# A change to a kernel

A Trainium2 kernel in raw Bass. Each change is traced through the code before it is run; then its result is given, and at the end why.

## The inputs

The reference program's inputs, by name, type and shape:

~~~text
x: float32 [32, 128, 128]
itok_B_34_63: int32 [32]
fside_Bx16xSxS_0: float32 [32, 16, 128, 128]
itok_B_6_14: int32 [32]
mask_Bx1xSxS_bk0: bool [32, 1, 128, 128]
L0_cond_W_ada: float32 [128, 256]
L0_cond_b_ada: float32 [256]
L0_cond_Wq: float32 [128, 128]
L0_cond_bq: float32 [128]
L0_cond_Wk: float32 [128, 128]
L0_cond_bk: float32 [128]
L0_cond_Wv: float32 [128, 128]
L0_cond_bv: float32 [128]
L0_cond_Wo: float32 [128, 128]
L0_cond_bo: float32 [128]
L0_cond_W1: float32 [128, 512]
L0_cond_b1: float32 [512]
L0_cond_W2: float32 [512, 128]
L0_cond_b2: float32 [128]
L0_cond_g2: float32 [128]
L0_cond_beta2: float32 [128]
L1_cond_ln_g: float32 [128]
L1_cond_ln_b: float32 [128]
L1_cond_subj_emb: float32 [32, 64]
L1_cond_hyp_w1: float32 [64, 128]
L1_cond_hyp_b1: float32 [128]
L1_cond_hyp_w2: float32 [128, 128]
L1_cond_hyp_b2: float32 [128]
L1_cond_sty_w1: float32 [128, 64]
L1_cond_sty_b1: float32 [64]
L1_cond_sty_w2: float32 [64, 256]
L1_cond_sty_b2: float32 [256]
L1_cond_router_w: float32 [128, 8]
L1_cond_exp_w1: float32 [8, 128, 512]
L1_cond_exp_b1: float32 [8, 512]
L1_cond_exp_w2: float32 [8, 512, 128]
L1_cond_exp_b2: float32 [8, 128]
~~~

## The kernel

This version passes the check below. Parts that the changes do not touch are left out, as marked.

~~~python
from contextlib import ExitStack
import numpy as np
import concourse.bass as bass
from concourse import mybir
ALU = mybir.AluOpType
ACT = mybir.ActivationFunctionType
AX = mybir.AxisListType
F32 = mybir.dt.float32
BF16 = mybir.dt.bfloat16
I32 = mybir.dt.int32
U32 = mybir.dt.uint32
U8 = mybir.dt.uint8
P = 128
NB = 32
# ... lines 15 to 17 left out
E = 8
TOPK = 2
# ... lines 20 to 25 left out
MASKED = -3.0e38
# ... lines 27 to 29 left out
ROW = 138
DEST, GATE = 136, 137
TOKENS = NB * P
REGION = TOKENS + P
MAX_TILES = TOPK * TOKENS // P + E - 1
TILES = -(-MAX_TILES // 4) * 4
NOWHERE = 4 * TOPK * TOKENS
EPS, EPS_T = 1e-5, 1e-8
# ... lines 38 to 41 left out
class At:
    def __init__(self, unit, i, c, count=None):
        self.unit, self.i, self.c = unit, i, c
        self.count = count or (NB if unit == 4 else NB // 2)
# ... lines 46 to 48 left out
    def ring(self, r):
        return self.c % r
    def turn(self, r):
        return self.i * (self.unit // r) + self.c // r
    def __bool__(self):
        return not isinstance(self.i, int) or 0 <= self.v < self.count
# ... lines 55 to 59 left out
    def batch(self, lag):
        return At(4, self.i, self.b - lag)
    def pair(self, ahead):
        return At(2, self.i, (self.b + ahead) // 2)
def wait(eng, sem, value):
    if not isinstance(value, int) or value > 0:
        eng.wait_ge(sem, value)
def wait_first(eng, *options):
    for exists, sem, value in options:
        if exists:
            wait(eng, sem, value)
            return
# ... lines 72 to 78 stand in the diff
        if after and s in after:
            after[s]()
    with eng.Fori(LOOP_FROM, LOOP_TO) as i:
        for b in range(4):
            slot(Slot(i, b))
    for s in range(4 * LOOP_TO, LAST_SLOT + 1):
# ... lines 85 to 93 left out
def build(nc, a, out, phases=3):
    ctx = ExitStack()
    with ctx:
# ... lines 97 to 102 left out
        y_scr = nc.dram_tensor("y_scr", (TOPK * TOKENS + P, P), F32, kind="Internal").ap()
        ident = sb("ident", [P, P])
        ident_b = sb("ident_b", [P, P], BF16)
        before = sb("before", [P, P], BF16)
        ones_b = sb("ones_b", [P, P], BF16)
        m_half = sb("m_half", [P, 4])
        iota_e = sb("iota_e", [P, E])
        iota_p = sb("iota_p", [P, 1])
        dest_tab = sb("dest_tab", [P, NB, TOPK])
# ... lines 112 to 176 left out
        row = sb("row", [P, 4, TOPK, ROW])
        stat_f = sb("stat_f", [P, 2, 6])
        stat_2, stat_3, stat_t = (sb(n, [P, 6]) for n in ("stat_2", "stat_3", "stat_t"))
        mv_f = sb("mv_f", [P, 2, 2, 2])
        mv_2, mv_3, mv_t = (sb(n, [P, 2, 2]) for n in ("mv_2", "mv_3", "mv_t"))
# ... lines 182 to 184 left out
        top8 = sb("top8", [P, 8])
        ix8 = sb("ix8", [P, 8], U32)
        ix_f = sb("ix_f", [P, TOPK])
        gate = sb("gate", [P, 4])
        hot = sb("hot", [P, 2, TOPK, E])
        hot_b = sb("hot_b", [P, E], BF16)
        count = sb("count", [P, E])
        pos = sb("pos", [P, E])
        pick = sb("pick", [P, TOPK, E])
        slot_f = sb("slot_f", [P, TOPK])
        slot_i = sb("slot_i", [P, 4, TOPK], I32)
        def res(n):
            return resid[:, bass.ds(n.v, 1), :].rearrange("p o d -> p (o d)")
# ... lines 198 to 202 left out
        m0, m1, m2 = bank("m0"), bank("m1"), bank("m2")
# ... lines 204 to 212 left out
        (p_xt, p_xb, p_qk, p_v, p_s, p_t, p_pv, p_den, p_ct, p_wo, p_n2, p_up, p_dn, p_zt, p_rr, p_pos) = (
            sem(n) for n in ("p_xt", "p_xb", "p_qk", "p_v", "p_s", "p_t", "p_pv", "p_den", "p_ct", "p_wo", "p_n2",
                             "p_up", "p_dn", "p_zt", "p_rr", "p_pos"))
        (a_xt, a_qk, a_exp, a_c, a_ct, a_h2, a_tanh, a_ht, a_rr, a_gate, a_hf, a_mask,
         a_part) = (
            sem(n) for n in ("a_xt", "a_qk", "a_exp", "a_c", "a_ct", "a_h2", "a_tanh", "a_ht", "a_rr", "a_gate", "a_hf",
                             "a_mask", "a_part"))
        (v_statf, v_xn, v_xb, v_v, v_part, v_s, v_ctx, v_x2, v_n2, v_u, v_gelu, v_x3, v_z, v_statt,
         v_hf, v_route, v_pos) = (
            sem(n) for n in ("v_statf", "v_xn", "v_xb", "v_v", "v_part", "v_s", "v_ctx", "v_x2", "v_n2",
                             "v_u", "v_gelu", "v_x3", "v_z", "v_statt", "v_hf", "v_route", "v_pos"))
        v_gates = sem("v_gates")
        v_mv, v_posc, v_hf3, v_rt = sem("v_mv"), sem("v_posc"), sem("v_hf3"), sem("v_rt")
        (g_rf, g_r2, g_r3, g_rt, g_sub, g_b2) = (sem(n) for n in ("g_rf", "g_r2", "g_r3", "g_rt", "g_sub", "g_b2"))
        g_rows = [sem(f"g_rows{r}") for r in range(4)]
# ... lines 228 to 244 left out
        def _(sp):
            def load(dst, src, sem_):
                sp.dma_start(dst, src).then_inc(sem_, 16)
            load(ints[:], a["ints"].rearrange("(o k) b -> o k b", o=1).broadcast_to((P, 2, NB)), c_loaded)
# ... lines 249 to 252 left out
            load(rows_bc[:], a["rows"].rearrange("(o k) d -> o k d", o=1).broadcast_to((P, 3, P)), w_loaded)
# ... lines 254 to 259 left out
            def load_x(j):
                wait(sp, v_xn, 2 * (j.v - 1))
                settle(sp, j)
                sp.dma_start(x_in[:, j.ring(2)], a["x"][bass.ds(j.v * 2, 2)].rearrange("b t d -> t b d")).then_inc(
                    x_loaded[j.ring(2)], 16)
            def load_mask(j):
                wait(sp, a_mask, j.v - 1)
                settle(sp, j)
                sp.dma_start(mask_u8[:, j.ring(2)], a["mask"][bass.ds(j.v * 2, 2)].rearrange("b q k -> q b k")).then_inc(
                    mask_loaded[j.ring(2)], 16)
            def load_bias(n):
                wait(sp, p_t, 4 * (n.v - 3))
                settle(sp, n)
                for h0 in (0, 8):
                    sp.dma_start(score[:, n.ring(4), h0:h0 + 8],
                                 a["bias"][bass.ds(n.v, 1), h0:h0 + 8].rearrange("o h q k -> q (o h) k")).then_inc(
                        bias_loaded[n.ring(4)], 16)
            def store_parts(j):
                if not isinstance(j.v, int) or j.v >= 2:
                    sp.wait_ge(stack_loaded[j.ring(2)], 16 * 12 * (j.turn(2)))
                settle(sp, j)
                sp.wait_ge(v_part, 4 * (j.v + 1))
                settle(sp, j)
# ... lines 283 to 285 left out
            def load_stack(j):
                r = j.ring(2)
                sp.wait_ge(parts_stored, 32 * (j.v + 1))
                settle(sp, j)
                wait(sp, p_s, 8 * (j.v - 1))
                settle(sp, j)
                base = r * 6 * PART
                for hh in range(2):
                    for s0, n_sl in ((0, 3), (3, 3), (6, 2)):
                        rows = slice(64 * hh + HD * s0, 64 * hh + HD * (s0 + n_sl))
                        q_src = bass.AP(tensor=part_scr.tensor, offset=base + Q_PART[s0] * PART + hh * 64 * 2 * P,
                                        ap=[[0, n_sl], [8 * 2 * P, HD], [1, 8 * 2 * P]])
                        k_src = bass.AP(tensor=part_scr.tensor, offset=base + 3 * PART + hh * 64 * 2 * P,
# ... lines 299 to 304 left out
            def load_experts():
# ... lines 306 to 310 left out
                sp.dma_start(w_e[:, :, X_B2:EXPERT],
                             a["exp_b2"].rearrange("(o e) n -> o e n", o=1).broadcast_to((P, E, P))).then_inc(e_loaded, 16)
# ... lines 313 to 330 left out
            for e in range(PADS_SP, E):
                first = sp.value_load(pad_i[0:1, e:e + 1], min_val=0, max_val=E * REGION - P)
                sp.dma_start(rows_scr[bass.ds(first, P), :], zero_row[:, :]).then_inc(z_rows_sp, 16)
            for r in range(4):
                sp.wait_ge(g_rows[r], 32 * NB // 4)
# ... lines 336 to 339 left out
            def load_rows(n):
                wait(sp, mp_t, n.v - 3)
                settle(sp, n)
                wait(sp, mv_meta, n.v - 3)
                settle(sp, n)
                first = sp.value_load(tab[0:1, 1, bass.ds(n.v, 1)], min_val=0, max_val=E * REGION - P)
                sp.dma_start(rows_in[:, n.ring(4)], rows_scr[bass.ds(first, P), :]).then_inc(rows_loaded[n.ring(4)], 16)
# ... lines 347 to 354 left out
            for c in range(4):
                for k in range(TOPK):
# ... lines 357 to 365 left out
        def _(pool):
# ... lines 367 to 373 left out
            step(nc.gpsimd.memset(ones_b[:], 1.0), 4)
            step(nc.gpsimd.affine_select(out=before[:], in_=ones_b[:], compare_op=ALU.is_gt, fill=0.0, base=0,
                                         pattern=[[1, P]], channel_multiplier=-1), 5)
            step(nc.gpsimd.memset(m_half[:], -0.5), 6)
            step(nc.gpsimd.iota(iota_e[:], pattern=[[1, E]], base=0, channel_multiplier=0,
# ... lines 379 to 381 left out
            step(nc.gpsimd.iota(dest_tab[:], pattern=[[P, NB], [TOKENS, TOPK]], base=0, channel_multiplier=1,
                                allow_small_or_imprecise_dtypes=True), 9)
            step(nc.gpsimd.iota(count[:], pattern=[[REGION, E]], base=0, channel_multiplier=0,
# ... lines 385 to 389 left out
            step(nc.gpsimd.memset(zero_row[:, DEST:DEST + 1], float(NOWHERE)), 14)
            def sub(n, half):
                pool.wait_ge(v_s, 4 * n.v + 2 * half + 2)
                h0 = 8 * half
                sl = score[:, n.ring(4), h0:h0 + 8, :]
                nc.gpsimd.tensor_tensor(sl, sl, top[:, n.ring(2), h0:h0 + 8].unsqueeze(2).broadcast_to((P, 8, P)),
                                        ALU.subtract).then_inc(g_sub, 1)
            def slot(s):
                n = s.batch(3)
                if n:
                    pool.wait_ge(v_x2, 4 * n.v + 4)
                    nc.gpsimd.tensor_tensor(rs_2[:, n.ring(2):n.ring(2) + 1], mv_2[:, n.ring(2), 1:2], m_half[:, 0:1],
                                            ALU.pow).then_inc(g_r2, 1)
                if s.batch(1):
                    sub(s.batch(1), 1)
                if n:
                    wait(pool, v_x3, 4 * (n.v - 1) + 1)
                    nc.gpsimd.tensor_tensor(x_2b[:], res(n), b2_bc, ALU.add).then_inc(g_b2, 1)
                n = s.batch(4)
                if n:
# ... lines 410 to 416 stand in the diff
                    settle(pool, n)
                    for k in range(TOPK):
# ... lines 419 to 426 stand in the diff
                    nc.gpsimd.tensor_tensor(rs_t[:, n.ring(2):n.ring(2) + 1], mv_t[:, n.ring(2), 1:2], m_half[:, 0:1],
                                            ALU.pow).then_inc(g_rt, 1)
                if not s.odd and s.pair(6):
                    j = s.pair(6)
                    pool.wait_ge(v_statf, 4 * j.v + 4)
                    nc.gpsimd.tensor_tensor(rs_f[:, j.ring(2)], mv_f[:, j.ring(2), :, 1], m_half[:, 0:2],
# ... lines 433 to 443 left out
            for k in range(8):
                step(nc.gpsimd.memset(bass.AP(tensor=v_pad, offset=k * 8 * VW + HD,
# ... lines 446 to 448 left out
            for e in range(PADS_POOL):
                nc.gpsimd.indirect_dma_start(rows_scr[:, :], bass.IndirectOffsetOnAxis(ap=pad_i[:, e:e + 1], axis=0),
                                             zero_row[:, :], None).then_inc(z_rows, 16)
            def tile_slot(s):
                n = s.tile(3)
                if n:
                    pool.wait_ge(ma_y, n.v + 1)
                    settle(pool, n)
                    nc.gpsimd.indirect_dma_start(
                        y_scr[:, :], bass.IndirectOffsetOnAxis(ap=dest_i[:, n.ring(4):n.ring(4) + 1], axis=0),
                        y_g[:, n.ring(4)], None, bounds_check=TOPK * TOKENS - 1,
# ... lines 460 to 462 left out
        def _(act):
# ... lines 464 to 470 left out
            once(nc.scalar.activation(shift[:], m1[:, 0:NB], ACT.Identity, bias=cols[:, C_BADA_H:C_BADA_H + 1]))
# ... lines 472 to 492 left out
            def slot(s):
# ... lines 494 to 499 left out
                if n:
                    act.wait_ge(p_rr, n.v + 1)
                    wait(act, g_rows[n.ring(4)], 32 * n.turn(4))
                    nc.scalar.activation(row[:, n.ring(4), :, 0:P + E],
                                         m0[:, 0:P + E].unsqueeze(1).broadcast_to((P, TOPK, P + E)),
                                         ACT.Copy).then_inc(a_rr, 1)
# ... lines 506 to 508 left out
                if not s.odd and s.pair(4):
# ... lines 510 to 514 left out
                    for b in range(2):
                        nc.scalar.activation(x_t[:, j.ring(2), b * P:(b + 1) * P], m0[:, b * P:(b + 1) * P],
                                             ACT.Identity, bias=shift[:, bass.ds(j.v * 2 + b, 1)],
                                             scale=scale1[:, bass.ds(j.v * 2 + b, 1)]).then_inc(a_xt, 1)
                if s.odd and s.pair(3):
# ... lines 520 to 523 left out
                    nc.scalar.activation(qk_f[:, 0:2 * P], m0[:, 0:2 * P], ACT.Identity,
                                         bias=cols[:, C_BQ:C_BQ + 1], scale=float(HD) ** -0.5).then_inc(a_qk, 1)
# ... lines 526 to 531 left out
                if n:
                    act.wait_ge(p_n2, n.v + 1)
                    wait(act, p_up, n.v)
                    nc.scalar.activation(h_2[:], m2[:, 0:P], ACT.Identity, bias=cols[:, C_BETA2:C_BETA2 + 1],
                                         scale=cols[:, C_G2:C_G2 + 1]).then_inc(a_h2, 1)
                if p:
                    exps(p, 1)
                n = s.batch(2)
                if n:
# ... lines 541 to 546 stand in the diff
                    wait(act, v_gelu, n.v)
                    nc.scalar.activation(up_t[:], m2[:, :].rearrange("p (c t) -> p c t", c=NCH), ACT.Tanh,
                                         scale=0.851).then_inc(a_tanh, 1)
                n = s.batch(5)
                if n:
                    act.wait_ge(v_hf, n.v + 1)
                    wait(act, p_rr, n.v)
                    nc.scalar.activation(h_f[:], h_t[:, n.ring(2)], ACT.Identity, bias=coef[:, 2:3],
                                         scale=coef[:, 0:1]).then_inc(a_hf, 1)
                if p:
                    exps(p, 2)
                n = s.batch(4)
                if n:
# ... lines 560 to 569 stand in the diff
                    wait(act, p_s, 8 * (j.v - 1))
                    nc.scalar.activation(mask_b[:, j.ring(2)], mask_u8[:, j.ring(2)], ACT.Copy,
                                         scale=MASKED).then_inc(a_mask, 1)
                if p:
                    exps(p, 3)
            all_slots(act, slot, {-3: style_1, -2: style_2, -1: style_3, 0: style_4, 1: style_5})
            act.wait_ge(t_tab, 2)
            for e in range(PADS_POOL, PADS_SP):
                first = act.value_load(pad_i[0:1, e:e + 1], min_val=0, max_val=E * REGION - P)
                act.dma_start(rows_scr[bass.ds(first, P), :], zero_row[:, :]).then_inc(z_rows_act, 16)
            act.wait_ge(t_tab, TAB_STEPS)
            def tile_slot(s):
# ... lines 582 to 595 left out
                if n:
                    act.wait_ge(mv_y, n.v + 1)
                    wait(act, y_out[n.ring(4)], 16 * n.turn(4))
                    nc.scalar.activation(y_g[:, n.ring(4)], y_b[:, n.ring(2)], ACT.Copy,
                                         scale=gate_m[:, n.ring(4):n.ring(4) + 1]).then_inc(ma_y, 1)
            all_tiles(act, tile_slot)
        @block.vector
        def _(dve):
# ... lines 604 to 608 left out
            def stats_f(j, between=()):
                r = j.ring(2)
                dve.wait_ge(x_loaded[r], 16 * (j.turn(2) + 1))
                settle(dve, j)
# ... lines 613 to 615 left out
                settle(dve, j)
# ... lines 617 to 622 left out
                nc.vector.tensor_scalar(mv_f[:, r, :, 1], mv_f[:, r, :, 1], EPS, None, ALU.add).then_inc(v_statf, 2)
# ... lines 624 to 627 left out
            once(nc.vector.tensor_scalar(pre[:, 0], pre[:, 0], 0.01, 4000.0, ALU.mult, ALU.mult))
            once(nc.vector.tensor_scalar(pre[:, 1], pre[:, 0], cols[:, C_FREQ:C_FREQ + 1], None, ALU.mult))
# ... lines 630 to 634 left out
            once(nc.vector.tensor_scalar(pre[:, 2], pre[:, 1], 1.0 / two_pi, cols[:, C_PHASE:C_PHASE + 1],
                                         ALU.mult, ALU.add))
            once(nc.vector.tensor_scalar(pre[:, 2], pre[:, 2], magic, magic, ALU.add, ALU.subtract))
            once(nc.vector.scalar_tensor_tensor(pre[:, 3], pre[:, 2], -c1, pre[:, 1], ALU.mult, ALU.add))
            once(nc.vector.scalar_tensor_tensor(pre[:, 4], pre[:, 2], -c2, pre[:, 3], ALU.mult, ALU.add))
            once(nc.vector.scalar_tensor_tensor(pre[:, 3], pre[:, 2], -c3, pre[:, 4], ALU.mult, ALU.add))
            dve.wait_ge(pre_dve, 8)
            nc.vector.tensor_scalar(pre[:, 2], cols[:, C_PHASE:C_PHASE + 1].broadcast_to((P, NB)), two_pi, None,
                                    ALU.mult).then_inc(dve_const, 1)
            dve.wait_ge(dve_const, 1)
            nc.vector.tensor_tensor(pre[:, 4], pre[:, 3], pre[:, 2], ALU.add).then_inc(dve_const, 1)
# ... lines 646 to 649 left out
            once(nc.vector.tensor_scalar(scale1[:], m0[:, 0:NB], cols[:, C_BADA_S:C_BADA_S + 1], 1.0,
                                         ALU.add, ALU.add))
            once(nc.vector.tensor_scalar(cols[:, C_BQ:C_BQ + 1], cols[:, C_BQ:C_BQ + 1], float(HD) ** -0.5, None,
                                         ALU.mult))
            once(nc.vector.tensor_scalar(pre[0:NB, 2], ints[0:NB, 1], iota_p[0:NB, 0:1], None, ALU.is_equal))
# ... lines 655 to 662 left out
            def style_4():
                dve.wait_ge(pre_pe, 7)
                style(nc.vector.tensor_scalar(gamma[:, :, 0], t_ps[0][:, 0:NB], cols[:, C_SB2G:C_SB2G + 1], None,
                                              ALU.add))
                style(nc.vector.tensor_scalar(pre[:, 0], gamma[:, :, 0], -1.0, None, ALU.mult))
                style(nc.vector.tensor_tensor(pre[:, 1], pre[:, 0], gamma[:, :, 0], ALU.min))
            def style_5():
                dve.wait_ge(pre_act, 9)
                style(nc.vector.scalar_tensor_tensor(gamma[:, :, 0], gamma[:, :, 0], 0.0, pre[:, 11],
                                                     ALU.max, ALU.add))
                style(nc.vector.tensor_scalar(gamma[:, :, 0], gamma[:, :, 0], EPS_T, None, ALU.add))
                style(nc.vector.tensor_scalar(gamma[:, :, 1], gamma[:, :, 0], -1.0, None, ALU.mult))
            def norm_f(j):
# ... lines 676 to 678 left out
                for b in range(2):
                    nc.vector.tensor_scalar(x_n[:, b], x_in[:, r, b], mv_f[:, r, b, 0:1], rs_f[:, r, b:b + 1],
                                            ALU.subtract, ALU.mult).then_inc(v_xn, 1)
            def scores(n, c, *between):
                between = list(between) + [None] * (4 - len(between))
                if n:
                    if c == 0:
                        dve.wait_ge(bias_loaded[n.ring(4)], 32 * (n.turn(4) + 1))
                        wait(dve, g_sub, 2 * (n.v - 1))
                    dve.wait_ge(p_s, 4 * n.v + c + 1)
                    settle(dve, n)
                for k, step in enumerate(between):
                    if n:
                        h = 4 * c + k
                        ins = nc.vector.tensor_tensor_reduce(
                            score[:, n.ring(4), h, :], s_ps[c % 2][:, k * P:(k + 1) * P], score[:, n.ring(4), h, :],
                            1.0, -3.4e38, ALU.add, ALU.max, top[:, n.ring(2), h:h + 1])
                        if k == 3:
                            ins.then_inc(v_s, 1)
                    if step:
                        step()
            def stats(n, src, st, mv, eps, s_, k):
                if not n:
                    return ()
                def first():
                    if k == 4:
                        dve.wait_ge(s_, k * n.v + 1)
                        settle(dve, n)
                    nc.vector.bn_stats(st[:], src).then_inc(s_, 1)
                def second():
                    dve.wait_ge(s_, k * n.v + k - 2)
                    settle(dve, n)
                    nc.vector.bn_aggr(mv[:, n.ring(2)], st[:]).then_inc(s_, 1)
                def third():
                    dve.wait_ge(s_, k * n.v + k - 1)
                    nc.vector.tensor_scalar(mv[:, n.ring(2), 1:2], mv[:, n.ring(2), 1:2], eps, None,
                                            ALU.add).then_inc(s_, 1)
                return first, second, third
# ... lines 717 to 722 left out
            def b1_part(k):
# ... lines 724 to 727 left out
                    make(nc.vector.memset(sel[:], 0.0))
                src = b1_f[rows]
                for m in range(k):
                    make(nc.vector.tensor_copy(b1_t[rows, m], src))
                    make(nc.vector.tensor_tensor(b1_r[rows, m], src, b1_t[rows, m], ALU.subtract))
                    src = b1_r[rows, m]
# ... lines 734 to 743 stand in the diff
                    dve.wait_ge(g_b2, n.v + 1)
# ... lines 745 to 769 stand in the diff
                    c9 = m1[:, 0:2 * VW].rearrange("p (h c) -> p h c", c=VC)
                    nc.vector.reciprocal(r_den[:], c9[:, :, HD]).then_inc(v_ctx, 1)
                    dve.wait_ge(v_ctx, 2 * n.v + 1)
# ... lines 773 to 796 stand in the diff
                    nc.vector.tensor_tensor(resid[:, bass.ds(j.v * 2, 2), :],
                                            m0[:, 0:2 * P].rearrange("p (b d) -> p b d", b=2),
                                            bo_bc.unsqueeze(1).broadcast_to((P, 2, P)), ALU.add).then_inc(v_xb, 1)
                if s.odd and s.pair(1):
                    j = s.pair(1)
                    dve.wait_ge(p_v, j.v + 1)
                    if isinstance(j.v, int) and j.v == 0:
                        dve.wait_ge(const_ready, CONSTS)
                    for b in range(2):
                        r = (2 * j.c + b) % 4
                        wait(dve, p_pv, 4 * (j.v * 2 + b - 3))
                        dst = bass.AP(tensor=v_pad, offset=r * 2 * 8 * VW,
                                      ap=[[4 * 2 * 8 * VW, P], [8 * VW, 2], [VW + VC, 8], [1, HD]])
                        nc.vector.tensor_tensor(dst, m0[:, b * P:(b + 1) * P].rearrange("p (t h d) -> p t h d", t=2, d=HD),
                                                bv_bc.rearrange("p (t h d) -> p t h d", t=2, d=HD),
                                                ALU.add).then_inc(v_v, 1)
                n = s.batch(5)
                if n:
                    r = n.ring(2)
                    dve.wait_ge(g_rt, n.v + 1)
                    b_n = beta[:, bass.ds(n.v, 1)]
                    wait(dve, a_hf, n.v)
                    nc.vector.tensor_tensor(coef[:, 0:2], gamma[:, bass.ds(n.v, 1), :].rearrange("p o k -> p (o k)"),
                                            rs_t[:, r:r + 1].broadcast_to((P, 2)), ALU.mult).then_inc(v_hf3, 1)
                    dve.wait_ge(v_hf3, n.v + 1)
                    nc.vector.scalar_tensor_tensor(coef[:, 2:3], mv_t[:, r, 0:1], coef[:, 1:2], b_n,
                                                   ALU.mult, ALU.add).then_inc(v_hf, 1)
                n = s.batch(4)
                if n:
                    dve.wait_ge(g_r3, n.v + 1)
                    wait(dve, p_zt, n.v)
                    nc.vector.tensor_scalar(z_3[:], res(n), mv_3[:, n.ring(2), 0:1],
# ... lines 829 to 861 stand in the diff
                    wait(dve, p_dn, n.v)
                    nc.vector.scalar_tensor_tensor(act_1[:], up_t[:], 1.0,
                                                   m2[:, :].rearrange("p (c t) -> p c t", c=NCH),
                                                   ALU.add, ALU.mult).then_inc(v_gelu, 1)
                if s.odd and s.pair(5):
                    norm_f(s.pair(5))
                if s.odd and s.pair(3):
# ... lines 869 to 871 left out
                    nc.vector.tensor_tensor(qk_r[:], qk_f[:], flat[0], ALU.subtract).then_inc(v_part, 2)
                n = s.batch(2)
                if n:
                    dve.wait_ge(p_wo, n.v + 1)
                    nc.vector.tensor_tensor(res(n), m1[:, 0:P], res(n),
                                            ALU.add).then_inc(v_x2, 1)
                scores(s.batch(0), 3, *(stats(n, res(n), stat_2, mv_2, EPS, v_x2, 4) if n else ()))
                if s.odd and s.pair(3):
# ... lines 880 to 882 left out
                    nc.vector.tensor_tensor(flat[2], qk_r[:], flat[1], ALU.subtract).then_inc(v_part, 1)
                n = s.batch(4)
                if n:
                    dve.wait_ge(a_ht, n.v + 1)
                    settle(dve, n)
                chain = list(stats(n, h_t[:, n.ring(2)], stat_t, mv_t, EPS_T, v_statt, 3)) if n else []
# ... lines 889 to 894 left out
            def tile_rounding():
                dve.wait_ge(const_ready, 11)
                nc.vector.tensor_scalar(base_e[:], base_e[:], 0.5 - 0.5 / P, None, ALU.add).then_inc(dve_const, 1)
# ... lines 898 to 905 left out
            dve.wait_ge(v_pos, 2 * NB)
            dve.wait_ge(const_ready, 12)
            table(V.tensor_scalar(pad_f[:], count[:], iota_p[:, 0:1], None, ALU.add))
            table(V.tensor_copy(pad_i[:], pad_f[:]))
            table(V.scalar_tensor_tensor(run[:, 0, 4:], count[:], 1.0 / P, base_e[:], ALU.mult, ALU.add))
            table(V.tensor_scalar(run[:, 0, 4:], run[:, 0, 4:], magic, magic, ALU.add, ALU.subtract))
            for k in range(3):
                table(V.tensor_tensor(run[:, k + 1, 4:], run[:, k, 4:], run[:, k, 4 - 2 ** k:4 + E - 2 ** k], ALU.add))
            table(V.tensor_scalar(past[:, 1], run[:, 0, 4:], -float(P), float(REGION), ALU.mult, ALU.add))
            table(V.tensor_scalar(past[:, 0, 0:E - 1], run[:, 3, 4:3 + E], iota_p[:, 0:1], None, ALU.is_le))
            table(V.tensor_reduce(tc[:, 0:1], past[:, 0, 0:E - 1], AX.X, ALU.add))
            table(V.tensor_tensor(past[:, 2, 0:E - 1], past[:, 0, 0:E - 1], past[:, 1, 0:E - 1], ALU.mult))
            table(V.tensor_reduce(tc[:, 1:2], past[:, 2, 0:E - 1], AX.X, ALU.add))
            table(V.scalar_tensor_tensor(tc[:, 2:3], iota_p[:], float(P), tc[:, 1:2], ALU.mult, ALU.add))
            table(V.tensor_tensor(tc[:, 3:4], tc[:, 2:3], count[:, E - 1:E], ALU.min))
# ... lines 921 to 924 left out
            def fetch_expert(n):
                e = dve.value_load(tab[0:1, 0, bass.ds(n.v, 1)], min_val=0, max_val=E - 1)
                wait(dve, mv_y, n.v - 3)
                nc.vector.tensor_copy(w_now[n.ring(4)], w_e[:, bass.ds(e, 1), :].rearrange("p o f -> p (o f)")).then_inc(
                    mv_w, 1)
            fetch_expert(At(4, 0, 0, TILES))
            def tile_slot(s):
# ... lines 932 to 934 left out
                if n:
                    dve.wait_ge(mp_dn, n.v + 1)
                    wait(dve, ma_y, n.v - 1)
                    nc.vector.tensor_tensor(y_b[:, n.ring(2)], [m0, m1][n.ring(2)][:, 0:P],
                                            w_now[n.ring(4)][:, X_B2:EXPERT], ALU.add).then_inc(mv_y, 1)
                n = s.tile(0)
                if n:
                    r = n.ring(4)
                    dve.wait_ge(rows_loaded[r], 16 * (n.turn(4) + 1))
                    wait(dve, y_out[r], 16 * n.turn(4))
                    nc.vector.tensor_copy(dest_i[:, r:r + 1], rows_in[:, r, DEST:DEST + 1])
                    nc.vector.tensor_copy(gate_m[:, r:r + 1], rows_in[:, r, GATE:GATE + 1]).then_inc(mv_meta, 1)
            all_tiles(dve, tile_slot)
            for c in range(4):
                dve.wait_ge(y_loaded[c], 32)
                for k in range(TOPK):
                    nc.vector.tensor_tensor(resid[:, 8 * c:8 * c + 8, :], resid[:, 8 * c:8 * c + 8, :],
                                            score[:, c, 8 * k:8 * k + 8, :], ALU.add).then_inc(summed, 1)
                    dve.wait_ge(summed, 2 * c + k + 1)
        @block.tensor
        def _(pe):
            mm = nc.tensor.matmul
            pe.wait_ge(c_loaded, 16 * N_C)
            pe.wait_ge(pre_act, 2)
            mm(m0[:, 0:NB], w_ada[:, 0:P], pre[:, 6], start=True, stop=True).then_inc(pre_pe, 1)
            mm(m1[:, 0:NB], w_ada[:, P:2 * P], pre[:, 6], start=True, stop=True).then_inc(pre_pe, 1)
            pe.wait_ge(w_loaded, 16 * N_W)
            pe.wait_ge(pre_dve, 12)
            mm(c_ps[0:64, 0:NB], subj[:], pre[0:NB, 2], start=True, stop=True).then_inc(pre_pe, 1)
            def style_1():
                pe.wait_ge(style_dve, 1)
                mm(t_ps[0][:, 0:NB], hyp_w1, pre[0:64, 3], start=True, stop=True).then_inc(pre_pe, 1)
            def style_2():
                pe.wait_ge(pre_act, 4)
                mm(t_ps[1][:, 0:NB], hyp_w2, pre[:, 7], start=True, stop=True).then_inc(pre_pe, 1)
            def style_3():
                pe.wait_ge(pre_act, 5)
                mm(c_ps[0:64, 0:NB], sty_w1, pre[:, 8], start=True, stop=True).then_inc(pre_pe, 1)
                pe.wait_ge(const_ready, 18)
            def style_4():
                pe.wait_ge(pre_act, 6)
                mm(t_ps[0][:, 0:NB], sty_w2[:, 0:P], pre[0:64, 9], start=True, stop=True).then_inc(pre_pe, 1)
                mm(t_ps[1][:, 0:NB], sty_w2[:, P:2 * P], pre[0:64, 9], start=True, stop=True).then_inc(pre_pe, 1)
# ... lines 978 to 980 left out
            def scores(n, c):
                j_r, b = (n.c // 2) % 2, n.c % 2
                if c == 0:
                    pe.wait_ge(stack_loaded[j_r], 16 * 12 * (n.i + n.c // 4 + 1))
                    pe.wait_ge(a_mask, n.i * 2 + n.c // 2 + 1)
                wait(pe, v_s, 4 * n.v + c - 1)
                ps = s_ps[c % 2]
                mm(ps[:, :], ident_b[:], mask_b[:, j_r, b].unsqueeze(1).broadcast_to((P, 4, P)), start=True, stop=False,
                   skip_group_check=True)
                for k in range(2):
                    pr = 2 * c + k
                    ins = mm(ps[:, k * 2 * P:(k + 1) * 2 * P], q_st[:, j_r, pr, b * P:(b + 1) * P],
                             k_st[:, j_r, :, pr, b * P:(b + 1) * P], start=False, stop=True,
                             skip_group_check=True)
                ins.then_inc(p_s, 1)
            def turn(n, c):
                if c % 2 == 0:
                    pe.wait_ge(g_sub, 2 * n.v + c // 2 + 1)
                wait(pe, a_exp, 4 * n.v + c - 1)
                for k in range(4):
                    ins = pe.transpose(t_ps[c % 2][:, k * P:(k + 1) * P], score[:, n.ring(4), 4 * c + k, :], ident[:])
                ins.then_inc(p_t, 1)
            def values(n, c):
# ... lines 1004 to 1007 left out
                for k in range(4):
                    h = 4 * c + k
                    ins = mm(c_ps[0:VW, (h // 8) * P:(h // 8 + 1) * P], v_pad[:, n.ring(4), h // 8, h % 8, :],
                             prob[:, c % 2, k * P:(k + 1) * P], start=(h % 8 == 0), stop=(h % 8 == 7))
                ins.then_inc(p_pv, 1)
            def slot(s):
                n, p = s.batch(0), s.batch(1)
                if p:
                    turn(p, 0)
                if n:
                    scores(n, 0)
                rr6 = (s.batch(6), a_rr, s.batch(6).v + 1)
# ... lines 1020 to 1027 left out
                if s.odd and s.pair(3):
                    j = s.pair(3)
                    pe.wait_ge(a_xt, 2 * j.v + 2)
                    wait_first(pe, rr6, zt5, (True, v_xb, s.pair(3).v + 1))
                    mm(m0[:, 0:2 * P], w_q, x_t[:, j.ring(2)], start=True, stop=True)
                    mm(m0[:, 2 * P:4 * P], w_k, x_t[:, j.ring(2)], start=True, stop=True).then_inc(p_qk, 1)
# ... lines 1034 to 1040 stand in the diff
                if p:
                    values(p, 0)
                if s.batch(3):
                    d = s.batch(3)
                    pe.wait_ge(v_n2, d.v + 1)
                    wait(pe, v_x3, 4 * (d.v - 1) + 1)
                    pe.transpose(m2[:, 0:P], n_2[:], ident[:]).then_inc(p_n2, 1)
                if p:
                    turn(p, 1)
                if n:
                    scores(n, 1)
# ... lines 1052 to 1056 left out
                    ins.then_inc(p_xb, 1)
                if s.odd and s.pair(1):
                    j = s.pair(1)
                    wait_first(pe, (s.pair(3), a_qk, 2 * s.pair(3).v + 2), rr6, zt5)
                    for b in range(2):
                        ins = mm(m0[:, b * P:(b + 1) * P], x_t[:, j.ring(2), b * P:(b + 1) * P], w_v,
# ... lines 1063 to 1070 stand in the diff
                    pe.wait_ge(a_h2, d.v + 1)
                    mm(m2[:, :], b1_p[:], sel[:].rearrange("p c t -> p (c t)"), start=True, stop=False,
                       skip_group_check=True)
                    for c in range(NCH):
                        ins = mm(m2[:, c * P:(c + 1) * P], w_1[:, c * P:(c + 1) * P], h_2[:], start=False, stop=True,
                                 skip_group_check=True)
# ... lines 1077 to 1079 left out
                if p:
                    turn(p, 2)
                if n:
                    scores(n, 2)
                if s.batch(4):
                    d = s.batch(4)
                    pe.wait_ge(v_z, d.v + 1)
                    wait_first(pe, (not s.odd and s.pair(4), v_xb, s.pair(4).v + 1),
                               (s.odd and s.pair(1), v_v, 2 * s.pair(1).v + 2), rr6, zt5)
                    pe.transpose(m0[:, 0:P], z_3[:], ident[:]).then_inc(p_zt, 1)
# ... lines 1090 to 1095 stand in the diff
                if p:
                    turn(p, 3)
                if n:
                    scores(n, 3)
                if s.batch(5):
                    d = s.batch(5)
                    pe.wait_ge(a_hf, d.v + 1)
# ... lines 1103 to 1114 stand in the diff
                    for c in range(NCH):
                        ins = mm(m2[:, 0:P], act_1[:, c], w_2[:, c], start=(c == 0), stop=(c == NCH - 1))
                    ins.then_inc(p_dn, 1)
                if p:
                    values(p, 3)
            all_slots(pe, slot, {-3: style_1, -2: style_2, -1: style_3, 0: style_4,
                                 2: lambda: pe.wait_ge(b1_ready, B1_STEPS)})
            pe.wait_ge(t_tab, TAB_STEPS - 1)
            mm(c_ps[0:1, 0:P], tc[:, 0:1], ident[:], start=True, stop=True)
            mm(c_ps[0:1, P:2 * P], tc[:, 3:4], ident[:], start=True, stop=True).then_inc(mp_tab, 1)
            pe.wait_ge(t_tab, TAB_STEPS)
            pe.wait_ge(e_loaded, 16 * N_E)
            def tile_slot(s):
                n = s.tile(1)
                if n:
# ... lines 1130 to 1132 left out
                    for c in range(NCH):
                        ins = mm(s_ps[n.ring(2)][:, c * P:(c + 1) * P], w_now[n.ring(4)][:, X_W1 + c * P:X_W1 + (c + 1) * P],
# ... lines 1135 to 1137 left out
                if n:
                    pe.wait_ge(rows_loaded[n.ring(4)], 16 * (n.turn(4) + 1))
# ... lines 1140 to 1142 left out
                if n:
                    pe.wait_ge(ma_relu, n.v + 1)
                    wait(pe, mv_y, n.v - 1)
                    for c in range(NCH):
                        ins = mm([m0, m1][n.ring(2)][:, 0:P], hid[:, n.ring(2), c],
# ... lines 1148 to 1190 left out
~~~

## The check

Each version is built for the chip and then run in the instruction-level simulator with its race detector on. The run must end, and the outputs must be finite and agree with the reference within bounds. A version can fail by a data race, a semaphore race, a deadlock, NaN or inf, wrong values, a read of memory that it has not written, or a refusal by the build. The simulator fills memory that was never written with NaN and refuses most reads of bytes that still belong to an earlier tile. The race detector takes semaphore waits and drains, with what follows from them, as order. Queue order serves between TensorE's matmuls and transposes, except in the row-tile case below; on another engine it does not order a compute instruction's write after an earlier compute instruction's read, whatever the distance. It also counts as data races, when nothing orders them, two engines on one PSUM bank and 32-partition quadrant, reads included; two matmuls from different row tiles of one tiling mode into one bank and quadrant; and two Pool instructions in which different Q7 cores both read or both write the same 16 partitions, the cores being counted from each operand's start partition. A wait on an engine's compute instruction covers its earlier compute instructions. Most reads of SBUF or PSUM bytes last written under another tensor's name are refused, padding included.

## Change 1, to the kernel above

~~~diff
--- before.py
+++ after.py
@@ -72,7 +72,7 @@
 def settle(eng, n):
     if not isinstance(n.i, int):
         eng.nop(nofuse=True)
-FIRST_SLOT, LOOP_FROM, LOOP_TO, LAST_SLOT = -4, 2, 6, 38
+FIRST_SLOT, LOOP_FROM, LOOP_TO, LAST_SLOT = -4, 2, 6, 37
 def all_slots(eng, slot, after=None):
     for s in range(FIRST_SLOT, 4 * LOOP_FROM):
         slot(Slot(s // 4, s % 4))
@@ -410,7 +410,9 @@
                     pool.wait_ge(v_x3, 4 * n.v + 4)
                     nc.gpsimd.tensor_tensor(rs_3[:, n.ring(2):n.ring(2) + 1], mv_3[:, n.ring(2), 1:2], m_half[:, 0:1],
                                             ALU.pow).then_inc(g_r3, 1)
-                n = s.batch(7)
+                if s.batch(0):
+                    sub(s.batch(0), 0)
+                n = s.batch(6)
                 if n:
                     pool.wait_ge(v_gates, 2 * n.v + 2)
                     pool.wait_ge(v_pos, 2 * n.v + 2)
@@ -419,8 +421,6 @@
                         nc.gpsimd.indirect_dma_start(
                             rows_scr[:, :], bass.IndirectOffsetOnAxis(ap=slot_i[:, n.ring(4), k:k + 1], axis=0),
                             row[:, n.ring(4), k, :], None).then_inc(g_rows[n.ring(4)], 16)
-                if s.batch(0):
-                    sub(s.batch(0), 0)
                 n = s.batch(4)
                 if n:
                     pool.wait_ge(v_statt, 3 * n.v + 3)
@@ -541,6 +541,10 @@
                     act.wait_ge(p_ct, n.v + 1)
                     wait(act, p_wo, n.v)
                     nc.scalar.activation(ctx_t[:], m1[:, 0:P], ACT.Copy).then_inc(a_ct, 1)
+                n = s.batch(6)
+                if n:
+                    act.wait_ge(v_route, 3 * n.v + 2)
+                    nc.scalar.activation(gate[:, 1:2], gate[:, 0:1], ACT.Tanh, scale=0.5).then_inc(a_gate, 1)
                 n = s.batch(3)
                 if n:
                     act.wait_ge(p_up, n.v + 1)
@@ -560,10 +564,6 @@
                     act.wait_ge(p_zt, n.v + 1)
                     nc.scalar.activation(h_t[:, n.ring(2)], m0[:, 0:P], ACT.Identity, bias=cols[:, C_LNB:C_LNB + 1],
                                          scale=cols[:, C_LNG:C_LNG + 1]).then_inc(a_ht, 1)
-                n = s.batch(6)
-                if n:
-                    act.wait_ge(v_route, 3 * n.v + 2)
-                    nc.scalar.activation(gate[:, 1:2], gate[:, 0:1], ACT.Tanh, scale=0.5).then_inc(a_gate, 1)
                 if s.odd and s.pair(1):
                     j = s.pair(1)
                     act.wait_ge(mask_loaded[j.ring(2)], 16 * (j.turn(2) + 1))
@@ -734,10 +734,6 @@
                 make(nc.vector.tensor_copy(b1_p[rows], src))
                 make(nc.vector.tensor_copy(sel[rows], ident_b[rows, rows].unsqueeze(2).broadcast_to((NCH, NCH, P))))
             def slot(s):
-                n = s.batch(7)
-                if n:
-                    dve.wait_ge(p_pos, n.v + 1)
-                    nc.vector.tensor_tensor(pos[:], m1[:, 0:E], count[:], ALU.add).then_inc(v_posc, 1)
                 n = s.batch(4)
                 if n:
                     dve.wait_ge(p_dn, n.v + 1)
@@ -745,25 +741,51 @@
                     wait(dve, v_z, n.v)
                     nc.vector.scalar_tensor_tensor(res(n), m2[:, 0:P], 0.5,
                                                    x_2b[:], ALU.mult, ALU.add).then_inc(v_x3, 1)
-                n = s.batch(7)
-                if n:
-                    dve.wait_ge(v_posc, 5 * n.v + 1)
-                    nc.vector.tensor_tensor(count[:], m1[:, E:2 * E], count[:], ALU.add).then_inc(v_pos, 1)
                 n = s.batch(4)
-                scores(s.batch(0), 0, *(stats(n, res(n), stat_3, mv_3, EPS, v_x3, 4) if n else ()))
+                first, second, third = stats(n, res(n), stat_3, mv_3, EPS, v_x3, 4) if n else (None, None, None)
+                n = s.batch(6)
+                if n:
+                    lg = row[:, n.ring(4), 0, P:P + E]
+                    def largest(n=n, lg=lg, also=first):
+                        if also:
+                            also()
+                        dve.wait_ge(a_rr, n.v + 1)
+                        settle(dve, n)
+                        nc.vector.max(top8[:], lg).then_inc(v_rt, 1)
+                    def find(n=n, lg=lg, also=second):
+                        if also:
+                            also()
+                        dve.wait_ge(v_rt, 4 * n.v + 1)
+                        settle(dve, n)
+                        nc.vector.max_index(ix8[:], top8[:], lg).then_inc(v_rt, 1)
+                        wait(dve, a_gate, n.v)
+                        nc.vector.tensor_tensor(gate[:, 0:1], top8[:, 1:2], top8[:, 0:1],
+                                                ALU.subtract).then_inc(v_route, 2)
+                    def to_float(n=n, also=third):
+                        if also:
+                            also()
+                        dve.wait_ge(v_rt, 4 * n.v + 2)
+                        nc.vector.tensor_copy(ix_f[:], ix8[:, 0:TOPK]).then_inc(v_rt, 1)
+                    def one_hot(n=n):
+                        dve.wait_ge(v_rt, 4 * n.v + 3)
+                        nc.vector.tensor_tensor(hot[:, n.ring(2)], ix_f[:].unsqueeze(2).broadcast_to((P, TOPK, E)),
+                                                iota_e[:].unsqueeze(1).broadcast_to((P, TOPK, E)),
+                                                ALU.is_equal).then_inc(v_rt, 1)
+                    scores(s.batch(0), 0, largest, find, to_float, one_hot)
+                else:
+                    scores(s.batch(0), 0, first, second, third)
                 n = s.batch(3)
                 if n:
                     dve.wait_ge(g_r2, n.v + 1)
                     wait(dve, p_n2, n.v)
                     nc.vector.tensor_scalar(n_2[:], res(n), mv_2[:, n.ring(2), 0:1],
                                             rs_2[:, n.ring(2):n.ring(2) + 1], ALU.subtract, ALU.mult).then_inc(v_n2, 1)
-                n = s.batch(7)
-                if n:
-                    dve.wait_ge(a_gate, n.v + 1)
-                    wait(dve, g_rows[n.ring(4)], 32 * n.turn(4))
-                    for k in range(TOPK):
-                        nc.vector.tensor_scalar(row[:, n.ring(4), k, GATE:GATE + 1], gate[:, 1:2], k - 0.5, 0.5,
-                                                ALU.mult, ALU.add).then_inc(v_gates, 1)
+                n = s.batch(6)
+                if n:
+                    dve.wait_ge(v_rt, 4 * n.v + 4)
+                    wait(dve, p_pos, n.v)
+                    nc.vector.tensor_tensor(hot_b[:], hot[:, n.ring(2), 0], hot[:, n.ring(2), 1],
+                                            ALU.add).then_inc(v_route, 1)
                 n = s.batch(2)
                 if n:
                     dve.wait_ge(p_den, n.v + 1)
@@ -773,24 +795,7 @@
                     wait(dve, p_ct, n.v)
                     nc.vector.tensor_tensor(ctx_n[:].rearrange("p (h d) -> p h d", d=HD), c9[:, :, 0:HD],
                                             r_den[:].unsqueeze(2).broadcast_to((P, H, HD)), ALU.mult).then_inc(v_ctx, 1)
-                n = s.batch(7)
-                if n:
-                    hot_n = hot[:, n.ring(2)]
-                    def pick_rows(n=n, hot_n=hot_n):
-                        nc.vector.tensor_tensor(pick[:], hot_n, pos[:].unsqueeze(1).broadcast_to((P, TOPK, E)),
-                                                ALU.mult).then_inc(v_posc, 1)
-                    def sum_rows(n=n):
-                        dve.wait_ge(v_posc, 5 * n.v + 2)
-                        nc.vector.tensor_reduce(slot_f[:], pick[:], AX.X, ALU.add).then_inc(v_posc, 1)
-                    def put_dest(n=n):
-                        nc.vector.tensor_copy(row[:, n.ring(4), :, DEST],
-                                              dest_tab[:, bass.ds(n.v, 1), :]).then_inc(v_posc, 2)
-                    def put_rows(n=n):
-                        dve.wait_ge(v_posc, 5 * n.v + 5)
-                        nc.vector.tensor_copy(slot_i[:, n.ring(4)], slot_f[:]).then_inc(v_pos, 1)
-                    scores(s.batch(0), 1, pick_rows, sum_rows, put_dest, put_rows)
-                else:
-                    scores(s.batch(0), 1)
+                scores(s.batch(0), 1)
                 if not s.odd and s.pair(4):
                     j = s.pair(4)
                     dve.wait_ge(p_xb, j.v + 1)
@@ -829,33 +834,37 @@
                                             rs_3[:, n.ring(2):n.ring(2) + 1], ALU.subtract, ALU.mult).then_inc(v_z, 1)
                 n = s.batch(6)
                 if n:
-                    lg = row[:, n.ring(4), 0, P:P + E]
-                    dve.wait_ge(a_rr, n.v + 1)
-                    settle(dve, n)
-                    nc.vector.max(top8[:], lg).then_inc(v_rt, 1)
-                    def find(n=n, lg=lg):
-                        dve.wait_ge(v_rt, 4 * n.v + 1)
-                        settle(dve, n)
-                        nc.vector.max_index(ix8[:], top8[:], lg).then_inc(v_rt, 1)
-                        wait(dve, a_gate, n.v)
-                        nc.vector.tensor_tensor(gate[:, 0:1], top8[:, 1:2], top8[:, 0:1],
-                                                ALU.subtract).then_inc(v_route, 2)
-                    def to_float(n=n):
-                        dve.wait_ge(v_rt, 4 * n.v + 2)
-                        nc.vector.tensor_copy(ix_f[:], ix8[:, 0:TOPK]).then_inc(v_rt, 1)
-                    def one_hot(n=n):
-                        dve.wait_ge(v_rt, 4 * n.v + 3)
-                        nc.vector.tensor_tensor(hot[:, n.ring(2)], ix_f[:].unsqueeze(2).broadcast_to((P, TOPK, E)),
-                                                iota_e[:].unsqueeze(1).broadcast_to((P, TOPK, E)),
-                                                ALU.is_equal).then_inc(v_rt, 1)
-                    def both_hot(n=n):
-                        dve.wait_ge(v_rt, 4 * n.v + 4)
-                        wait(dve, p_pos, n.v)
-                        nc.vector.tensor_tensor(hot_b[:], hot[:, n.ring(2), 0], hot[:, n.ring(2), 1],
-                                                ALU.add).then_inc(v_route, 1)
-                    scores(s.batch(0), 2, find, to_float, one_hot, both_hot)
+                    dve.wait_ge(p_pos, n.v + 1)
+                    if s.batch(2):
+                        dve.wait_ge(a_ct, s.batch(2).v + 1)
+                    nc.vector.tensor_tensor(pos[:], m1[:, 3 * P:3 * P + E], count[:], ALU.add).then_inc(v_posc, 1)
+                    dve.wait_ge(v_posc, 5 * n.v + 1)
+                    nc.vector.tensor_tensor(count[:], m1[:, 3 * P + E:3 * P + 2 * E], count[:], ALU.add).then_inc(v_pos, 1)
+                n = s.batch(6)
+                if n:
+                    hot_n = hot[:, n.ring(2)]
+                    def pick_rows(n=n, hot_n=hot_n):
+                        nc.vector.tensor_tensor(pick[:], hot_n, pos[:].unsqueeze(1).broadcast_to((P, TOPK, E)),
+                                                ALU.mult).then_inc(v_posc, 1)
+                    def sum_rows(n=n):
+                        dve.wait_ge(v_posc, 5 * n.v + 2)
+                        nc.vector.tensor_reduce(slot_f[:], pick[:], AX.X, ALU.add).then_inc(v_posc, 1)
+                    def put_dest(n=n):
+                        nc.vector.tensor_copy(row[:, n.ring(4), :, DEST],
+                                              dest_tab[:, bass.ds(n.v, 1), :]).then_inc(v_posc, 2)
+                    def put_rows(n=n):
+                        dve.wait_ge(v_posc, 5 * n.v + 5)
+                        nc.vector.tensor_copy(slot_i[:, n.ring(4)], slot_f[:]).then_inc(v_pos, 1)
+                    scores(s.batch(0), 2, pick_rows, sum_rows, put_dest, put_rows)
                 else:
                     scores(s.batch(0), 2)
+                n = s.batch(6)
+                if n:
+                    dve.wait_ge(a_gate, n.v + 1)
+                    wait(dve, g_rows[n.ring(4)], 32 * n.turn(4))
+                    for k in range(TOPK):
+                        nc.vector.tensor_scalar(row[:, n.ring(4), k, GATE:GATE + 1], gate[:, 1:2], k - 0.5, 0.5,
+                                                ALU.mult, ALU.add).then_inc(v_gates, 1)
                 n = s.batch(3)
                 if n:
                     dve.wait_ge(a_tanh, n.v + 1)
@@ -1034,7 +1043,7 @@
                 if s.batch(2):
                     d = s.batch(2)
                     pe.wait_ge(a_c, d.v + 1)
-                    wait_first(pe, (s.batch(7), v_pos, 2 * s.batch(7).v + 1), (s.batch(3), v_x2, 4 * s.batch(3).v + 1))
+                    wait_first(pe, (s.batch(3), v_x2, 4 * s.batch(3).v + 1))
                     for t in range(2):
                         ins = pe.transpose(m1[:, t * VW:(t + 1) * VW], ctx_u[:, t * P:(t + 1) * P], ident[0:VW, 0:VW])
                     ins.then_inc(p_den, 1)
@@ -1063,8 +1072,13 @@
                                  start=True, stop=True)
                     ins.then_inc(p_v, 1)
                 if s.batch(2):
-                    d = s.batch(2)
-                    pe.wait_ge(v_ctx, 2 * d.v + 2)
+                    pe.wait_ge(v_ctx, 2 * s.batch(2).v + 2)
+                if s.batch(6):
+                    d = s.batch(6)
+                    pe.wait_ge(v_route, 3 * d.v + 3)
+                    mm(m1[:, 3 * P:3 * P + E], before[:], hot_b[:], start=True, stop=True)
+                    mm(m1[:, 3 * P + E:3 * P + 2 * E], ones_b[:], hot_b[:], start=True, stop=True).then_inc(p_pos, 1)
+                if s.batch(2):
                     pe.transpose(m1[:, 0:P], ctx_n[:], ident[:]).then_inc(p_ct, 1)
                 if s.batch(3):
                     d = s.batch(3)
@@ -1090,6 +1104,8 @@
                 if s.batch(2):
                     d = s.batch(2)
                     pe.wait_ge(a_ct, d.v + 1)
+                    if s.batch(6):
+                        pe.wait_ge(v_pos, 2 * s.batch(6).v + 1)
                     mm(m1[:, 0:P], ctx_t[:], w_o, start=True, stop=True).then_inc(p_wo, 1)
                 if p:
                     values(p, 2)
@@ -1103,12 +1119,6 @@
                     wait_first(pe, (s.batch(4), a_ht, s.batch(4).v + 1), rr6)
                     pe.transpose(m0[:, 0:P], h_f[:], ident[:])
                     mm(m0[:, P:P + E], h_f[:], w_r, start=True, stop=True).then_inc(p_rr, 1)
-                if s.batch(6):
-                    d = s.batch(6)
-                    pe.wait_ge(v_route, 3 * d.v + 3)
-                    wait_first(pe, (s.batch(2), v_x2, 4 * s.batch(2).v + 1), (s.batch(7), v_pos, 2 * s.batch(7).v + 1))
-                    mm(m1[:, 0:E], before[:], hot_b[:], start=True, stop=True)
-                    mm(m1[:, E:2 * E], ones_b[:], hot_b[:], start=True, stop=True).then_inc(p_pos, 1)
                 if s.batch(3):
                     d = s.batch(3)
                     pe.wait_ge(v_gelu, d.v + 1)
~~~

### Trace

1. Hunks in order.
- `LAST_SLOT` 38 to 37.
- Pool: `sub(s.batch(0), 0)` moves ahead of the row scatter; the scatter goes from batch(7) to batch(6) (`row`, `slot_i`, `v_gates`, `v_pos`, `g_rows`).
- ACT: the gate Tanh of batch(6) moves up, behind the `ctx_t` copy (`gate`, `v_route`, `a_gate`).
- DVE: `pos` and `count` updates of batch(7) removed from the slot head.
- DVE: `max`, `max_index`, `to_float`, `one_hot` move into `scores(.., 0)`; `hot_b` follows `n_2`.
- DVE: `pick_rows` to `put_rows` move from `scores(.., 1)` to `scores(.., 2)`, batch(6); `pos` and `count` read `m1[:, 3P:3P+2E]`; the GATE writes follow `scores(.., 2)`.
- PE: the `p_den` wait loses its `v_pos` option; the two `p_pos` matmuls move ahead of the `p_ct` transpose, into `m1` columns 384 to 399; `p_wo` gains a `v_pos` wait; the old `p_pos` block goes, with its `wait_first`.

2. Slot range. The largest lag is now 6; batch 31 falls in slot 37, the last one run. After the slots `dve.wait_ge(v_pos, 2 * NB)` needs 64 and each batch adds two. SP needs `g_rows[r]` at 32·32/4 = 256, from 8 batches of two DMAs at 16. Both totals are reached.

3. Bank `m1`, order on PE within slot s: `p_den` transposes (batch 2), `p_pos` matmuls (batch 6), `p_ct` transpose, `p_wo` matmul. Columns 384 to 399 lie inside 512 fp32. The Trainium skill, "PSUM — Partial Sum Buffer", counts two engines in one bank and quadrant as a collision even at disjoint columns, so here every pair of accesses by two different engines in the bank needs a semaphore.
- `p_pos` matmuls against DVE's `c9` reads: `pe.wait_ge(v_ctx, 2 * s.batch(2).v + 2)` stands ahead of them.
- DVE's `pos` read against the `p_ct` transpose and ACT's `ctx_t` copy: `dve.wait_ge(a_ct, s.batch(2).v + 1)`, and that copy waits `p_ct`.
- `p_wo` write against DVE's reads: the new `pe.wait_ge(v_pos, 2 * s.batch(6).v + 1)`. The `count` update is the first `v_pos` increment of the batch, and the wait covers the earlier `pos` read.
- `p_den` of slot s+1 waits `v_x2` at 4·n+1 of batch(3), which is DVE's read of `p_wo` in slot s, later than the `pos` and `count` reads. Batch(2) exists up to slot 33 and batch(3) covers slots 3 to 34, so the option holds wherever it matters.

4. Tail, slots 34 to 37: no batch(2), so no `v_ctx` wait, and the removed `wait_first` had a `v_pos` option. Is the `p_pos` write of batch n ordered after the `m1` reads of slot s−1? It waits `v_route` at 3n+3, raised by DVE's `hot_b` add in slot s. That add comes after slot s−1's `count` update and `v_x2` add on DVE, and a wait covers earlier instructions. ACT's last `ctx_t` copy (slot 33) is covered through DVE's `a_ct` wait there. The gap is closed by `pe.wait_ge(v_route, 3 * d.v + 3)`.

5. Cycles in a middle slot, s = 10 (n6 = 4, n2 = 8). DVE `largest` waits `a_rr` ≥ 5, from an ACT block early in the slot function that waits `p_rr` ≥ 5, raised by PE at batch(5) in slot 9. PE's `rr6` names that block as batch(6); its `n =` line is left out. `find` waits `a_gate` ≥ 4 from slot 9. ACT's Tanh waits `v_route` ≥ 14 (3·4+2), raised inside DVE's first `scores`. PE waits `v_route` ≥ 15 from `hot_b`, which precedes `v_ctx` on DVE and needs `v_rt` ≥ 20 and `p_pos` ≥ 4 only. DVE then waits `p_pos` ≥ 5 and `a_ct` ≥ 9 after `v_xb`, `v_v`, `v_hf`, `v_z`; PE raises `p_xb` and `p_v` before `p_pos`. PE's `p_wo` waits `v_pos` ≥ 9: the `count` update stands before DVE's `scores(.., 2)` and after `v_z`, which needs `g_r3` and the previous `p_zt`. PE's `p_zt` of this slot precedes `p_wo` and needs `v_z`, raised before DVE blocks. Every wait points backwards.

6. Pool order: `g_r3`, `sub(batch 0, 0)` (`v_s` ≥ 4n+2, after DVE's second `scores`), scatter (`v_gates` ≥ 2n+2, `v_pos` ≥ 2n+2, after the third `scores`), then `g_rt` (`v_statt`, end of DVE's slot). These follow DVE's order. DVE's `g_rt` wait at batch(5) is met in the previous slot, and `g_sub` keeps the order half 1 of n−1, half 0 of n.

7. `v_route`: `find` adds 2 (3n+2), `hot_b` adds 1 (3n+3). ACT waits 3n+2 and PE 3n+3, each reached first by one instruction. `v_rt` runs 4n+1 to 4n+4 as before. `v_posc` runs `pos` 5n+1, `pick` 5n+2, reduce 5n+3, `put_dest` 5n+5, the order of the passing code with the same waits.

8. `gate`. Does ACT's write of `gate[:, 1:2]` for batch n pass DVE's GATE reads for n−1? Those reads now lie in slot s−1, before `find` of slot s, and the Tanh waits `v_route` ≥ 3n+2 from `find`. DVE's write of `gate[:, 0:1]` waits `a_gate` ≥ n, and its read of column 1 waits `a_gate` ≥ n+1.

9. Same-engine hazards on DVE, where queue order does not serve.
- `top8` written by `max` of n, read by `max_index` and the subtract of n−1: DVE waited `v_rt` ≥ 4(n−1)+4, raised by `one_hot`, which follows both. The same wait covers `ix8` and `ix_f`.
- `hot` ring 2, written by `one_hot` of n, last read by `pick_rows` of n−2: covered by the `v_posc` 5(n−2)+2 wait.
- `hot_b`: `wait(dve, p_pos, n.v)` covers PE's previous read.
- `pos` written for n, read by `pick_rows` of n−1: the wait 5(n−1)+2 in `sum_rows`. `pick_rows` of n reads it after the wait 5n+1.
- `count` written for n−1, read for n: `v_posc` ≥ 5(n−1)+5 comes from `put_dest`, later on DVE than that write. The in-place update waits 5n+1 for the `pos` read.
- `slot_f` written for n, read by `put_rows` of n−1: `max` of n follows that copy and DVE waits `v_rt` ≥ 4n+1.
- `stat_3` chain: `first`, `second`, `third` keep their order and waits through `also`.

10. `row` and `slot_i`, ring 4. `put_dest` and `put_rows` come before DVE's own `g_rows` wait now. Can they overwrite a slot that the scatter of n−4 still reads? For n = 4, ring 0, turn 1: ACT runs `wait(act, g_rows[0], 32)` before the copy that raises `a_rr`, and `largest` waits `a_rr` ≥ 5 earlier in the slot, so the order follows. `put_dest` touches column 136, apart from ACT's 0 to 135. The scatter of n waits for both GATE writes and `put_rows`; ACT's copy is behind those through `a_rr`.

11. Values. Each `p_pos` matmul is a group of its own with `start=True`; the same page states that this clears bits and leaves data, so columns 384 to 399 survive the `p_ct` transpose until DVE reads them. They are written under `m1` before the first read (slot 6, `p_pos` ≥ 1). Each DVE add has one PSUM input. `count` advances in batch order, once per batch. The declaration of `bank` is left out.

12. No race, cycle or miscount was found in the printed lines. The riskiest new access is DVE's read of `m1[:, 3P:3P+2E]` between `p_ct` and `p_wo`, closed by `dve.wait_ge(a_ct, s.batch(2).v + 1)` on one side and `pe.wait_ge(v_pos, 2 * s.batch(6).v + 1)` on the other. The version is expected to pass.

Verdict before the run: it passes the check (chance of passing: 77 in 100).

### Result

The version passed the check.

## Why change 1 passed

A near version failed with a data race:

~~~text
PsumBankConflict: PSUM bank conflict (core 0): DVE READ(m1) and the earlier PE WRITE(m1) both use PSUM bank 6, partitions 0-31, and nothing orders them: the earlier instruction is PE instruction #356 and engine DVE is only synchronized with PE instructions through #355.
Prior Instruction I-6255 :  PE Matmult out=[dt.float32@m1_set:[[512, 128], [1, 128]]] in=[dt.float32@ident_set:[[128, 128], [1, 128]], dt.float32@ctx_n_set:[[128, 128], [1, 128]]] start_tensor_calc=True stop_tensor_calc=True is_transpose=True tile_size=(128, 128) tile_position=(0, 0)  update:S[p_ct]++1
[cut]
~~~

From that version to this one:

~~~diff
--- before.py
+++ after.py
@@ -836,4 +836,6 @@
                 if n:
                     dve.wait_ge(p_pos, n.v + 1)
+                    if s.batch(2):
+                        dve.wait_ge(a_ct, s.batch(2).v + 1)
                     nc.vector.tensor_tensor(pos[:], m1[:, 3 * P:3 * P + E], count[:], ALU.add).then_inc(v_posc, 1)
                     dve.wait_ge(v_posc, 5 * n.v + 1)
~~~

The change moves the two `p_pos` matmuls ahead of `pe.transpose(m1[:, 0:P], ctx_n[:], ident[:])`, so that transpose, and ACT's `ctx_t` copy after it, now use `m1` near DVE's reads of `m1[:, 3 * P:3 * P + 2 * E]`. The columns differ (0 to 127 against 384 to 399), but the Trainium skill, "PSUM — Partial Sum Buffer", states that two engines in one bank and quadrant collide even at disjoint columns.

`dve.wait_ge(p_pos, n.v + 1)` covers PE only up to the second `p_pos` matmul, the instruction just before the transpose. The near version had only that wait. Its message agrees: DVE is synchronized through #355, and #356 is the transpose with `ctx_n` as input and `S[p_ct]++1`. The DVE read is cut off and is likely the `pos` add.

The added `dve.wait_ge(a_ct, s.batch(2).v + 1)` closes it. ACT's copy waits for `p_ct` and then raises `a_ct`, so one wait orders DVE after both the transpose and ACT's read. On the other side, `pe.wait_ge(v_pos, 2 * s.batch(6).v + 1)` holds the `p_wo` matmul back until both DVE reads end; a version without that line was not run. The pass is a simulator result only.

On a chip. No chip run of this version is shown, and a pass in the simulator leaves that open.

The trace in hindsight. Step 3 decided it, pairing DVE's `pos` read with the `p_ct` transpose and naming the `a_ct` wait; step 12 ranked that access riskiest, as the near run confirms. One detail of step 5 is wrong: for the single slot s = 10 it lists both `v_xb` and `v_v`, but `if not s.odd and s.pair(4)` and `if s.odd and s.pair(1)` let DVE raise only one of them in a slot. Its conclusion that no cycle exists is unaffected. Step 5 took ACT's `a_rr` block as batch(6) from `rr6`, since its `n =` line is left out, and step 10 rests on the same block. Steps 3 and 11 took `m1` as one bank of 512 fp32 with `bank` left out; the message's `m1_set:[[512, 128], [1, 128]]` and "bank 6" support that. The pass settles these doubts for the simulator.

To carry over. When matmuls are moved into free columns of a PSUM bank that is already in use, list every access to that bank between the new write and its reader's last read. Check that the reader's wait covers the PE writes issued after the awaited matmul and the other engines' reads, or that these are held back until the reader's last read ends, since disjoint columns in one bank and quadrant still collide.
